# A change to a kernel

A Trainium2 kernel in Tile. Each change is traced through the code before it is run; then its result is given, and at the end why.

## The inputs

From the reference program:

~~~python
kernel_name = 'mk_gnn_resnorm_d1_gnn_r8_99b27d'
_drawn_inputs = setup_inputs
def setup_inputs(seed: int=0):
    np.random.seed(seed)
    _w = jnp.asarray
    def _rec_inputs():
        import jax
        import jax.numpy as jnp
        _gk = jax.random.key(seed)
        x = -0.0003713 + 1 * jax.random.normal(jax.random.fold_in(_gk, 1), (6250, 128), jnp.float32)
        _s = jax.random.randint(jax.random.fold_in(_gk, 2), (100000,), 0, 6250, jnp.int32)
        _d = jax.random.randint(jax.random.fold_in(_gk, 3), (100000,), 0, 6250, jnp.int32)
        _loop = jnp.arange(6250, dtype=jnp.int32)
        src = jnp.concatenate([_s, _d, _loop])
        dst = jnp.concatenate([_d, _s, _loop])
        _o = jnp.argsort(dst, stable=True)
        src = src[_o]
        dst = dst[_o]
        edge_attr_128 = 5.93493e-05 + 1.00006 * jax.random.normal(jax.random.fold_in(_gk, 11), (206250, 128), jnp.float32)
        return (x, src, dst, edge_attr_128)
    x, src, dst, edge_attr_128 = _rec_inputs()
    def _L0_gnn_setup():
        import jax, jax.numpy as jnp
        import numpy as np
        N_NODES = 12500
        N_EDGES = 75000
        HIDDEN = 128
        key = jax.random.key(seed)
        ks = jax.random.split(key, 12)
        s = 0.05
        x = jax.random.normal(ks[0], (N_NODES, HIDDEN), dtype=jnp.float32)
        edge_index = jax.random.randint(ks[1], (2, N_EDGES), 0, N_NODES, dtype=jnp.int64)
        edge_features = jax.random.normal(ks[2], (N_EDGES, HIDDEN), dtype=jnp.float32)
        global_feat = jax.random.normal(ks[3], (1, HIDDEN), dtype=jnp.float32)
        W_c = jax.random.normal(ks[4], (3 * HIDDEN, HIDDEN), dtype=jnp.float32) * s
        b_c = jnp.zeros((HIDDEN,), dtype=jnp.float32)
        W1 = jax.random.normal(ks[5], (HIDDEN, HIDDEN), dtype=jnp.float32) * s
        b1 = jnp.zeros((HIDDEN,), dtype=jnp.float32)
        W2 = jax.random.normal(ks[6], (HIDDEN, HIDDEN), dtype=jnp.float32) * s
        b2 = jnp.zeros((HIDDEN,), dtype=jnp.float32)
        W3 = jax.random.normal(ks[7], (HIDDEN, HIDDEN), dtype=jnp.float32) * s
        b3 = jnp.zeros((HIDDEN,), dtype=jnp.float32)
        return {'x': x, 'edge_index': edge_index, 'edge_features': edge_features, 'global_feat': global_feat, 'W_c': W_c, 'b_c': b_c, 'W1': W1, 'b1': b1, 'W2': W2, 'b2': b2, 'W3': W3, 'b3': b3}
    _L0_gnn_all = _L0_gnn_setup()
    _L0_gnn_in = {k: v for k, v in _L0_gnn_all.items() if k in ('global_feat', 'W_c', 'b_c', 'W1', 'b1', 'W2', 'b2', 'W3', 'b3')}
    del _L0_gnn_all
    return {'x': x, 'src': src, 'dst': dst, 'edge_attr_128': edge_attr_128, 'L0_gnn_global_feat': _L0_gnn_in['global_feat'], 'L0_gnn_W_c': _L0_gnn_in['W_c'], 'L0_gnn_b_c': _L0_gnn_in['b_c'], 'L0_gnn_W1': _L0_gnn_in['W1'], 'L0_gnn_b1': _L0_gnn_in['b1'], 'L0_gnn_W2': _L0_gnn_in['W2'], 'L0_gnn_b2': _L0_gnn_in['b2'], 'L0_gnn_W3': _L0_gnn_in['W3'], 'L0_gnn_b3': _L0_gnn_in['b3']}
def setup_inputs(seed=0):
    import zlib
    import numpy as np
    out = dict(_drawn_inputs(seed))
    spreads = {'L0_gnn_b_c': (0.0, 0.8),
     'L0_gnn_b1': (0.0, 0.8),
     'L0_gnn_b2': (0.0, 0.303),
     'L0_gnn_b3': (0.0, 0.1)}
    factors = {}
    for name, (base, spread) in spreads.items():
        noise = np.random.default_rng([zlib.crc32(name.encode()), seed]).standard_normal(out[name].shape)
        drawn = base * np.exp(spread * noise) if base else spread * noise
        out[name] = jnp.asarray(drawn.astype(out[name].dtype))
    for name, factor in factors.items():
        out[name] = (out[name] * factor).astype(out[name].dtype)
    return out
~~~

## The kernel

This version passes the check below. Parts that the changes do not touch are left out, as marked.

~~~python
from contextlib import ExitStack
import concourse.bass as bass
import concourse.tile as tile
from concourse import mybir
from concourse._compat import with_exitstack
F32 = mybir.dt.float32
BF16 = mybir.dt.bfloat16
F16 = mybir.dt.float16
I32 = mybir.dt.int32
I16 = mybir.dt.int16
U8 = mybir.dt.uint8
AF = mybir.ActivationFunctionType
# ... lines 13 to 15 left out
P = 128
BL = 196
EPS = 1e-5
GROUPS = (28, 72, 124, 124, 124, 128, 124, 122)
ROOM, MIXED = 46, 8
ROOMS = (46, 40, 46)
ROWS_PER = (3.3126, 2.8437, 3.3282)
MIXED_PER = 0.5
# ... lines 24 to 26 left out
TARGETS = (1, 4, 8, 13, 18, 23, 28, 32, 34, 35)
LOAD_COLS = 16
PN = 122
STEP = 16
QUAD = 4
BLOCK = 2 * QUAD
SB = 32
PAIRS = 3
THREE = 3
MARK = 1024
FAR = float(1 << 15)
SPLIT = 112
# ... lines 39 to 46 left out
HALF = 4
SCATTER = 1.3
LOADED, CODED, COMPARED, GATHERED, SETTLED = 36.0, 21.0, 17.5, 14.0, 10.5
FIRST = 24.0
SHARE = 2
# ... lines 52 to 58 stand in the diff
SUMS = 2
ROWS = 4
BANKS = 3
TABLES = 6
# ... lines 63 to 98 stand in the diff
    W = D + 1
    groups = []
    s0 = 0
    for pairs in GROUPS:
        groups.append((s0, s0 + pairs))
        s0 += pairs
    G = len(groups)
    B_MAX = max(GROUPS)
    Q_MAX = 2 * B_MAX // QUAD
    assert Q_MAX <= 128
    STRIDE = ROOM + 2 * MIXED
    ROWS_ALL = NB * STRIDE * P
    kind = [0] + [1] * (NB - 2) + [2]
    rooms = [ROOMS[of] for of in kind]
# ... lines 113 to 115 left out
    def group_of(col):
        return next(g for g in range(G) if col <= 2 * groups[g][1])
    def sure(b, col):
        if col >= NC:
            return rooms[b]
        return max(0, int((ROWS_PER[kind[b]] * col - below(group_of(col))[0] - 2) // P))
    def sure_mixed(col):
        if col >= NC:
            return MIXED
# ... lines 125 to 153 stand in the diff
    neg_z = const.tile([P, 1], F32, name="neg_z")
    b2_c = const.tile([P, 1], F32, name="b2_c")
    neg_b2 = const.tile([P, 1], F32, name="neg_b2")
    b3_all = const.tile([P, D], F32, name="b3_all")
    rows_by = dram.tile([ROWS_ALL, ROW], F32, name="rows_by")
    totals = dram.tile([N + 2, D], F32, name="totals")
    put = {"todo": []}
    def rows_dma(out, in_):
        for _ in range(2):
            if put["todo"]:
                put["todo"].pop(0)()
        sync_dma(out, in_)
    def sync_dma(out, in_):
        return nc.sync.dma_start(out, in_).ins
    def blocks_of(w):
        return [(lo, hi, r) for lo, hi, r in ((0, w // P, P), (w // P, -(-w // P), w % P)) if lo < hi]
    def node_rows_of(pool, n0, n, bufs, load=sync_dma):
        t = pool.tile([P, 4, D], F32, name="x_sb", bufs=bufs)
        for lo, hi, r in blocks_of(n):
            m0 = n0 + lo * P
            load(t[:r, lo:hi, :],
                 x[m0:m0 + (hi - lo) * r, :].rearrange("(b p) d -> p b d", p=r))
        return t
    sums_p = ctx.enter_context(tc.tile_pool(name="chunks", bufs=AHEAD))
    hots = ctx.enter_context(tc.tile_pool(name="hots", bufs=4))
# ... lines 179 to 181 left out
    def small_bank():
        return ps.tile([P, 4, P], F32, name="small", bufs=2)
    with ExitStack() as phase:
        rows_p = phase.enter_context(tc.tile_pool(name="rows", bufs=ROWS))
        sort_p = phase.enter_context(tc.tile_pool(name="sort", bufs=5))
        pairs_in = phase.enter_context(tc.tile_pool(name="pairs_in", bufs=2))
        per = phase.enter_context(tc.tile_pool(name="per", bufs=2))
        keep = phase.enter_context(tc.tile_pool(name="keep", bufs=1))
        sets_p = phase.enter_context(tc.tile_pool(name="sets", bufs=1))
# ... lines 191 to 233 stand in the diff
            node = scratch("first")[:part.shape[0], :n]
            wrap = scratch("second")[:part.shape[0], :n]
            nc.vector.tensor_copy(node, part)
            nc.vector.tensor_scalar(wrap, node, 0.0, float(N), op0=ALU.is_lt, op1=ALU.mult)
            nc.vector.tensor_add(node, node, wrap)
            nc.vector.tensor_scalar(node, node, -1.0, float(N), op0=ALU.max, op1=ALU.min)
            nc.vector.tensor_scalar(wrap, node, 0.0, float(N + 1), op0=ALU.is_lt, op1=ALU.mult)
            nc.vector.tensor_add(part, node, wrap)
            return part, node, wrap
        def by_quad(t):
            return t.rearrange("p (m h c) -> p m h c", h=2, c=QUAD)
        def by_pair(t):
            return t.rearrange("p (m c h) -> p m h c", h=2, c=QUAD)
        def node_codes(g):
            s0, s1 = groups[g]
            if s1 > s0:
                a, b = 2 * s0, 2 * s1
                part, node, wrap = whole_nodes(pair_i[:, a:b], b - a)
                quot_i = wrap.bitcast(I32)
                nc.vector.tensor_scalar(quot_i, part, 1.0 / BL, 0.5 / BL - 0.5, op0=ALU.mult,
                                        op1=ALU.add)
                over = scratch("third")[:PN, :b - a]
                nc.vector.scalar_tensor_tensor(node, quot_i, -float(BL), part,
                                               op0=ALU.mult, op1=ALU.add)
                nc.vector.tensor_scalar(over, node, BL - 0.5, None, op0=ALU.is_gt)
                nc.vector.scalar_tensor_tensor(over, node, -0.5, over,
                                               op0=ALU.is_lt, op1=ALU.subtract)
                nc.vector.scalar_tensor_tensor(pair_low[:, a:b], over, float(BL), node,
                                               op0=ALU.mult, op1=ALU.add)
                if b > NF:
                    c = max(a, NF)
                    nc.vector.tensor_scalar(quot_i[:, c - a:], quot_i[:, c - a:], dump[:PN], None,
                                            op0=ALU.max)
                m = a + (b - a) // BLOCK * BLOCK
                nc.vector.tensor_tensor(by_quad(pair_block[:, a:m]), by_pair(quot_i[:, :m - a]),
                                        by_pair(over[:, :m - a]), op=ALU.subtract)
                if m < b:
                    nc.vector.tensor_sub(pair_block[:, m:b], quot_i[:, m - a:], over[:, m - a:])
        fills, scattered = [], []
        def apart(ins, mine, others, keep=()):
# ... lines 274 to 277 left out
        def fill_rows():
            todo = []
            def some(b, n, lo, hi):
                k = hi - lo
                rows = rows_by.rearrange("(s j) c -> s j c", j=STRIDE * P)[
# ... lines 283 to 309 left out
        def positions(g):
            s0, s1 = groups[g]
            steps = []
            sets = range(0, 2 * (s1 - s0), STEP)
            quads = 2 * (s1 - s0) // QUAD
# ... lines 315 to 320 left out
            def opened():
                if sets:
# ... lines 323 to 329 left out
                    own["earlier"] = per.tile([KB, 2, Q_MAX], F32, name="earlier", bufs=1)
# ... lines 331 to 334 left out
            def count_set(t):
# ... lines 336 to 338 left out
                cols = slice(2 * s0 + t, 2 * s0 + t + n)
# ... lines 340 to 398 left out
            def slot_set(t):
                small, m = small_of.pop(t), size(t) // BLOCK * BLOCK
                for lo, hi in ((0, m), (m, size(t))):
                    if lo == hi:
                        continue
                    to, of = slot_of[g][:PN, t + lo:t + hi], small[:PN, lo * NB:hi * NB]
                    if hi == m:
                        to = by_pair(to)
                        of = of.rearrange("p (m h c b) -> p m h c b", h=2, c=QUAD, b=NB)
                    else:
                        of = of.rearrange("p (t b) -> p t b", b=NB)
# ... lines 410 to 419 left out
            def all_sets2():
# ... lines 421 to 430 left out
                base = per.tile([KB, 1], F32, name="base")
# ... lines 432 to 448 left out
            def all_sets3():
# ... lines 450 to 460 left out
                v.tensor_reduce(much[:, 0:1], own["starts"][:, 1, :quads],
                                axis=mybir.AxisListType.X, op=ALU.max)
                flagged(much[:, 0:1], P + 0.5, ALU.is_gt)
                over = per.tile([KB, 2, Q_MAX], F32, name="over", bufs=1)[:, :, :quads]
                v.tensor_sub(over, total[:, :, :quads], awaited[:, :, :quads])
                v.tensor_reduce(much[:, 1:3], over, axis=mybir.AxisListType.X, op=ALU.min)
                v.tensor_reduce(much[:, 3:4], over[:, 0], axis=mybir.AxisListType.X, op=ALU.max)
                for k in range(2):
                    v.tensor_scalar(much[:, 4 + k:5 + k], awaited[:, k, 0:1], float(2 * s0 // QUAD),
# ... lines 470 to 522 left out
            def pair_set2(ts):
# ... lines 524 to 530 left out
                for h in range(2):
                    rows = slice(64 * h, 64 * h + 64)
# ... lines 533 to 553 left out
            base = 0
# ... lines 555 to 581 left out
        def visits():
            found, done, mixed_done = [], [0] * NB, [0] * NB
            def visit(order, col, b0, b1):
                of = []
                for b in (b0, b1):
                    if b is None:
                        continue
                    if b == b1 and b0 is not None:
                        to = sure_mixed(col)
# ... lines 591 to 593 left out
                    to = max(done[b], sure(b, col))
# ... lines 595 to 598 left out
            for v in range(len(TARGETS) - 1):
                for k in range(NB // 2 + v % 2):
                    to = TARGETS[v] + k * (TARGETS[v + 1] - TARGETS[v]) * 2 // NB
                    col = next(c for c in range(BLOCK, NC, BLOCK) if sure(1, c) >= min(to, TARGETS[-1]))
                    b = 2 * k - v % 2
                    visit(k, col, b if b >= 0 else None, b + 1 if b + 1 < NB else None)
            for b in range(0, NB, 2):
                visit(2 * b, NC, b, b + 1)
                if b + 2 < NB:
                    of = [(1 + h, b + 1 + h, j) for h in range(2)
# ... lines 609 to 613 left out
        def sum_steps():
# ... lines 615 to 648 left out
            def load(j):
                v, col, _, all_of = loads[j]
# ... lines 651 to 654 left out
                while q < len(all_of):
                    of, b, c = all_of[q]
# ... lines 657 to 659 left out
                for a, n, r in at:
                    ins = sync_dma(t[:, a:a + n].rearrange("p j c -> p (j c)"),
                                   rows_by[r * P:(r + n) * P, :].rearrange("(p j) c -> p (j c)", p=P))
                    late = scattered[max(0, col // 2 - LANES):col // 2] if col // 2 > awaits[0] else []
                    awaits[0] = max(awaits[0], col // 2)
                    for one in late:
                        tc.add_manual_dep(ins, one.name, SYNC, reason="every row is there")
                    apart(ins, "direct", ["scatter"], late)
            def place_in(j, q):
                all_of = loads[j][3]
                of, _, c = all_of[q]
# ... lines 671 to 674 left out
            def match(n):
                j, a, e = units_of[n]
                hot = hots.tile([P, HALF, BL], F32, name="hot")
# ... lines 678 to 691 left out
            def product(n):
                j, a, e = units_of[n]
                v, col, order, all_of = loads[j]
                t, hot = chunks[j], hots_of.pop(n)
# ... lines 696 to 698 left out
                    parts_of[v] = ps.tile([P, 2, BL], F32, name="part", bufs=SUMS)
                    met[v] = []
                part = parts_of[v]
                for q in range(a, e):
                    b = all_of[q][1]
                    first = b not in met[v]
                    met[v].append(b)
                    last = met[v].count(b) == in_visit[v].count(b)
# ... lines 707 to 714 left out
            def add():
                v, order, col, _ = pending.pop(0)
                part = parts_of.pop(v)
# ... lines 718 to 720 left out
                for bs, to in ((new, True), ([b for b in got if b not in new], False)):
# ... lines 722 to 724 left out
                    of = part[:, bs[0] - base_of[v]:bs[-1] - base_of[v] + 1].rearrange("p b n -> p (b n)")
# ... lines 726 to 731 left out
            found, load_at, match_at, product_at, freed, at = [], {}, [], {}, {}, 0.0
            opened = -1
            for n, (j, a, e) in enumerate(units_of):
                while opened < j or (opened + 1 < len(loads) and opened + 1 <= j + AHEAD - 1
                                     and opened + 1 - AHEAD in freed):
                    opened += 1
                    ready = FIRST + SCATTER * (loads[opened][1] // 2) + LAG
                    load_at[opened] = max(ready, freed.get(opened - AHEAD, 0.0))
                    found.append((load_at[opened], len(found), lambda j=opened: load(j)))
# ... lines 741 to 744 left out
                found.append((match_at[n], len(found), lambda n=n: match(n)))
                found.append((product_at[n], len(found), lambda n=n: product(n)))
# ... lines 747 to 749 left out
            def end():
                while pending:
                    add()
            found.append((at, len(found), end))
            return found
# ... lines 755 to 772 stand in the diff
                small = small_bank()
                nc.tensor.matmul(small[:, 0, :1], w_sb["w1"], c_bias, start=True, stop=True)
                nc.vector.tensor_add(z_bias, small[:, 0, :1], cols[:, 1:2])
                nc.vector.tensor_scalar(neg_z, z_bias, -1.0, None, op0=ALU.mult)
                small = small_bank()
                nc.tensor.matmul(small[:, 0, :1], w_sb["w2"], z_bias, start=True, stop=True)
                nc.vector.tensor_add(b2_c, small[:, 0, :1], cols[:, 2:3])
                nc.vector.tensor_scalar(neg_b2, b2_c, -1.0, None, op0=ALU.mult)
# ... lines 781 to 831 stand in the diff
            nc.scalar.copy(rows_at[i][:PN, :b - a, D:W], pair_low[:, a:b].unsqueeze(2))
        banks = []
        def opened_bank(closes):
            if len(banks) == BANKS:
                banks.pop(0)()
            banks.append(closes)
            return bank()[:, :THREE * W].rearrange("p (j c) -> p j c", j=THREE)
# ... lines 839 to 842 left out
        def compare(unit):
# ... lines 844 to 846 left out
            assert all((g, 2 * (c - groups[g][0] + lo + j) + n) in slots_done for j in range(m))
            hot = sort_p.tile([P, THREE, P], F32, name="sort_hot")
            hot_of[unit] = hot
            if (2 * i + n) % SHARE == 0:
                at = 2 * (c - groups[g][0] + lo) + n
                nc.vector.tensor_tensor(
                    hot[:PN, :m],
                    slot[:PN, at:at + 2 * m - 1:2].unsqueeze(2).to_broadcast([PN, m, P]),
                    slot_ps[:PN].unsqueeze(1).to_broadcast([PN, m, P]), op=ALU.is_equal)
                return
            for j in range(m):
                at = 2 * (c - groups[g][0] + lo + j) + n
                nc.scalar.activation(hot[:PN, j], by_slot[:PN], AF.Abs,
                                     bias=slot[:PN, at:at + 1], scale=-1.0)
            nc.scalar.activation(hot[:PN, :m], hot[:PN, :m], AF.Relu, bias=ones[:PN, :1],
                                 scale=-1.0)
        def gather(unit):
            i, lo, m, n = unit
            hot = hot_of.pop(unit)
            out = opened_bank(lambda: settle(unit))
            sorted_of[unit] = out
# ... lines 868 to 876 stand in the diff
            if unit not in sorted_of:
                return
            if i not in sets_at:
                sets_at[i] = pair_sets[i % SETS]
            out = sorted_of.pop(unit)
            for h in range(2):
                nc.scalar.copy(sets_at[i][64 * n:64 * n + 64, lo:lo + m, h, :W],
                               out[64 * h:64 * h + 64, :m, :])
        limits = {}
        def limit(rows):
            if rows not in limits:
                limits[rows] = nc.gpsimd.alloc_register(f"limit{rows}")
                nc.gpsimd.reg_mov(limits[rows], rows)
            return limits[rows]
        def scatter_row(i, j):
            g, c, k = pieces[i]
            assert (g, c - groups[g][0] + j) in pairs_done
            rows = sets_at[i]
            dst = rows_by.rearrange("(n two) c -> n (two c)", two=2)
            at = pair_of[g][:, c - groups[g][0] + j:c - groups[g][0] + j + 1]
            s = nc.gpsimd.indirect_dma_start(
                out=dst, out_offset=bass.IndirectOffsetOnAxis(ap=at, axis=0),
                in_=rows[:, j].rearrange("p a b -> p (a b)"), in_offset=None,
                bounds_check=limit(ROWS_ALL // 2 - 1), oob_is_err=False)
            apart(s.ins, "scatter", ["scatter"])
            if len(scattered) == FILLED_BY:
                for ins in fills:
# ... lines 904 to 992 stand in the diff
                begins.append(now)
                for j in range(k):
                    at_time.append((now, i, j))
                    now += SCATTER
                ends.append(now)
            first_at = [t for t, i, j in at_time][::LOAD_COLS // 2]
# ... lines 999 to 1013 stand in the diff
                events.append((t, len(events), step))
            def over(steps, t0, t1):
                for k, step in enumerate(steps):
                    when(t0 + (k + 0.5) / len(steps) * (t1 - t0), step)
            for i, t in enumerate(first_at):
# ... lines 1019 to 1021 left out
            for i, t in enumerate(begins):
                mine = units(i)
                for u, unit in enumerate(mine):
                    late_by = SCATTER * pieces[i][2] * u / len(mine)
                    when(t - COMPARED + late_by, lambda unit=unit: compare(unit))
                    when(t - GATHERED + late_by, lambda unit=unit: gather(unit))
# ... lines 1028 to 1034 stand in the diff
                nc.tensor.matmul(small[:1, 0, :6 * G], ones[:KB, :1], most_of, start=True, stop=True)
                many_f = per.tile([1, 1], F32, name="many_f", bufs=1)
                nc.vector.tensor_reduce(many_f, small[:1, 0, :6 * G], axis=mybir.AxisListType.X,
                                        op=ALU.add)
                nc.vector.tensor_copy(many_i, many_f)
            when(begins[last_pair], count_over)
            nodes, held = node_rows(), 0
            for g in range(G):
                mine = [q for q in range(len(pieces)) if pieces[q][0] == g]
                t0 = begins[mine[0]]
                t1 = max(ends[q] for q in mine)
                prep = []
                for k in range(g + 1 + (g > SOONER), min(G, g + 2 + (g >= SOONER))):
# ... lines 1048 to 1055 stand in the diff
                    over(part, middle, t1)
                    over(prep, t0, middle)
                else:
                    over(prep, t0 if g else 16.0, t0 + PREP * (t1 - t0))
            over(fill_rows(), *FILLS)
# ... lines 1061 to 1071 left out
    def node_layers(sums, ready):
        tiles = [(n0, min(4 * P, N - n0)) for n0 in range(0, N, 4 * P)]
        parts = [tiles[i:i + 3] for i in range(0, len(tiles) - 4, 3)]
        parts += [tiles[len(parts) * 3:-2], tiles[-2:]]
        assert sum(len(p) for p in parts) == len(tiles)
# ... lines 1077 to 1084 left out
                nc.tensor.matmul(z[:, :w], w_sb["w2"], h1.pop(n0)[:, :w], start=True, stop=True)
# ... lines 1086 to 1112 left out
                nc.tensor.matmul(y_ps[:r, q0 // P, :], h[:, q0:q0 + r], w_sb["w3"],
                                 start=True, stop=True)
# ... lines 1115 to 1158 left out
        with tc.manual_schedule(engines={ET.PE, ET.DVE, ET.Activation, ET.SP}):
            part_of = {t: k for k, part in enumerate(parts) for t in part}
            now, steps = None, list(sums)
# ... lines 1162 to 1172 left out
            for step in range(len(tiles) + 2):
                first, second, third = (tiles[k] if 0 <= k < len(tiles) else None
                                        for k in (step, step - 1, step - 2))
                if second:
                    z_of(2, *second)
                for layer, tile_ in ((1, first), (2, second)):
# ... lines 1179 to 1184 left out
                for layer, tile_ in ((1, first), (2, second)):
# ... lines 1186 to 1190 left out
                        now = open_part(parts[k])
                    last_layer(now, *third)
                    if third == parts[k][-1]:
                        norm(now, k == len(parts) - 1)
# ... lines 1195 to 1210 stand in the diff
            node = slow.tile([P, 1], F32, name="slow_node")
            wrap = slow.tile([P, 1], F32, name="slow_wrap")
            digit = slow.tile([P, 2], I32, name="slow_digit")
            digit_h = slow.tile([P, 2], BF16, name="slow_digit_h")
            v = nc.vector
            v.tensor_copy(node[:every], part[:every])
            v.tensor_scalar(wrap[:every], node[:every], 0.0, float(N), op0=ALU.is_lt, op1=ALU.mult)
            v.tensor_add(node[:every], node[:every], wrap[:every])
            v.tensor_scalar(node[:every], node[:every], -1.0, float(N), op0=ALU.max, op1=ALU.min)
            v.tensor_scalar(wrap[:every], node[:every], 0.0, float(N + 1),
                            op0=ALU.is_lt, op1=ALU.mult)
            v.tensor_add(node[:every], node[:every], wrap[:every])
            v.tensor_scalar(node[:every], node[:every], 1.0, None, op0=ALU.add)
            v.tensor_copy(part[:every], node[:every])
            v.tensor_scalar(digit[:every, 0:1], part[:every], 8, None, op0=ALU.arith_shift_right)
            v.tensor_scalar(digit[:every, 1:2], part[:every], 255, None, op0=ALU.bitwise_and)
            v.tensor_copy(digit_h[:every], digit[:every])
# ... lines 1228 to 1232 left out
            same = slow.tile([P, P], F32, name="slow_same")
# ... lines 1234 to 1240 left out
            at = slow.tile([P, 1], I32, name="slow_at")
            v.tensor_copy(sums[:every], out_ps[:every, :D])
            v.tensor_scalar(again[:every], out_ps[:every, D:W], most[:every], float(1 << 16),
                            op0=ALU.is_gt, op1=ALU.mult)
            v.tensor_add(at[:every], again[:every], node[:every])
            nc.gpsimd.indirect_dma_start(
                out=totals[:N + 2, :],
                out_offset=bass.IndirectOffsetOnAxis(ap=at[:every, :1], axis=0),
                in_=sums[:every], in_offset=None, bounds_check=N + 1, oob_is_err=False,
                compute_op=ALU.add)
        for a in range(0, N, P):
            r = min(P, N - a)
            back = slow.tile([P, D], F32, name="slow_back", bufs=2)
            nc.sync.dma_start(back[:r], totals[1 + a:1 + a + r, :])
            z = bank()
            nc.tensor.matmul(z[:, :r], back[:r], ident[:r, :r], start=True, stop=True)
# ... lines 1257 to 1277 stand in the diff
~~~

## The check

Each version is built for the chip and then run in the instruction-level simulator with its race detector on. The run must end, and the outputs must be finite and agree with the reference within bounds. A version can fail by a data race, a semaphore race, a deadlock, NaN or inf, wrong values, a read of memory that it has not written, or a refusal by the build. The simulator fills memory that was never written with NaN and refuses most reads of bytes that still belong to an earlier tile. Tile gives a tile its slot at its first write; tiles of one tag take their slots in the order in which the code first writes them, while other ready work may be reordered; a deadlock over slots is found when the kernel is built. The race detector takes semaphore waits and drains, with what follows from them, as order. Queue order serves between TensorE's matmuls and transposes, except in the row-tile case below; on another engine it does not order a compute instruction's write after an earlier compute instruction's read, whatever the distance. It also counts as data races, when nothing orders them, two engines on one PSUM bank and 32-partition quadrant, reads included; two matmuls from different row tiles of one tiling mode into one bank and quadrant; and two Pool instructions in which different Q7 cores both read or both write the same 16 partitions, the cores being counted from each operand's start partition. A wait on an engine's compute instruction covers its earlier compute instructions. Most reads of SBUF or PSUM bytes last written under another tensor's name are refused, padding included.

## Change 1, to the kernel above

~~~diff
--- before.py
+++ after.py
@@ -52,7 +52,8 @@
 PREP, LAG = 0.85, 11.0
 TOGETHER, BEHIND = 2, 1
 MATCHED, MULTIPLIED, RATE = 9.0, 1.5, 0.58
-NODES = (3, 6)
+NODES = (3, 4)
+TURNED = 2048
 APART = 3
 BATCH = 4
 SPAN = 48
@@ -63,36 +64,71 @@
 LANES = 12
 SYNC = mybir.DependencyInfo(mybir.DependencyClass.Sync, mybir.DependencyReason.DATA)
 NO_SYNC = mybir.DependencyInfo(mybir.DependencyClass.NoSync, mybir.DependencyReason.SCHED_ONLY)
+PLAIN = (("iota", BL + 1), ("part", 1), ("ident", P), ("weight", 1), ("most", 1), ("dump", 1),
+         ("by_slot", P), ("bucket_of", 7), ("quad_of", QUAD), ("twice", P // 2), ("half_p", 1),
+         ("before", P), ("awaited", 2 * (2 * max(GROUPS) // QUAD)))
+HALVES = tuple((name, P) for name in ("ident", "wide", "rank", "lower", "same", "earlier", "through",
+                                      "lower_or_all"))
+WEIGHTS = (("wc0", P), ("wc1", P), ("wc2", P), ("w1", P), ("w2", P), ("w3", P), ("b3", P), ("cols", 4))
+def tables_of(n_buckets):
+    import numpy as np
+    k, f = np.arange(P)[:, None], np.arange(P)[None, :]
+    quad, bucket = k // SB, k % SB
+    q_same, b_same = f // SB == quad, f % SB == bucket
+    first, last = bucket == 0, bucket == n_buckets - 1
+    t = {}
+    t["iota"] = np.arange(BL + 1)[None, :]
+    t["part"] = k
+    t["ident"] = k == f
+    t["weight"] = 2.0 ** (k - 64.0)
+    t["most"] = 2.5 * t["weight"]
+    t["dump"] = (k == PN - 1) * n_buckets
+    t["by_slot"] = MARK + 2 * (f % 64) + f // 64
+    rows_per = np.where(first, ROWS_PER[0], np.where(last, ROWS_PER[2], ROWS_PER[1])) * QUAD
+    mixed_per = ~first * (QUAD * MIXED_PER)
+    room = np.where(first, ROOMS[0], np.where(last, ROOMS[2], ROOMS[1])) * P + 0.5
+    t["bucket_of"] = np.concatenate([~first, 2 * last - 1, first * FAR, first, rows_per, mixed_per,
+                                     room], axis=1)
+    t["quad_of"] = (np.arange(QUAD)[None, :] == quad) * 0.5
+    t["twice"] = 2 * np.arange(P // 2)[None, :]
+    t["half_p"] = k % 64
+    t["before"] = -1.0 * ((f % SB - bucket == 1) & q_same)
+    quads = np.arange(2 * max(GROUPS) // QUAD)[None, :] + 1
+    t["awaited"] = np.concatenate([quads * rows_per, quads * mixed_per], axis=1)
+    t["wide"] = 256.0 * (k == f)
+    t["rank"] = MARK * (k == f) + (f > k)
+    t["lower"] = q_same & (f > k)
+    t["same"] = b_same
+    t["earlier"] = b_same & (f > k)
+    t["through"] = q_same & (f >= k)
+    t["lower_or_all"] = t["lower"].astype(int) + (q_same & (f % SB == 0))
+    return [np.concatenate([np.broadcast_to(np.asarray(t[n], np.float32), (P, w)) for n, w in names],
+                           axis=1) for names in (PLAIN, HALVES)]
 @with_exitstack
 def kernel_body(
     ctx: ExitStack,
     tc: tile.TileContext,
     x: bass.AP,
+    x_turned: bass.AP,
     src: bass.AP,
-    edge_attr: bass.AP,
-    global_feat: bass.AP,
-    w_c: bass.AP,
-    b_c: bass.AP,
-    w1: bass.AP,
-    b1: bass.AP,
-    w2: bass.AP,
-    b2: bass.AP,
-    w3: bass.AP,
-    b3: bass.AP,
+    edge: bass.AP,
+    weights_in: bass.AP,
+    plain_in: bass.AP,
+    half_in: bass.AP,
     out: bass.AP,
+    real_edges: int,
 ):
     nc = tc.nc
     N, D = x.shape
-    E = edge_attr.shape[0]
+    E = src.shape[0]
     assert D == P and E >= P
     NB = -(-N // BL)
     TB = sum(GROUPS)
     NC = 2 * TB
     assert NB <= SB and NB % 2 == 0
     KB = QUAD * SB
-    E0 = (PN - 1) * NC
-    NF = E - E0
-    assert 0 < NF <= NC and all(2 * pairs % BLOCK == 0 for pairs in GROUPS[:-1])
+    NF = real_edges - (PN - 1) * NC
+    assert E == PN * NC and 0 < NF <= NC and all(2 * pairs % BLOCK == 0 for pairs in GROUPS[:-1])
     assert 2 * GROUPS[-1] % QUAD == 0 and STEP % BLOCK == 0
     assert NB * STEP <= 4 * P and KB <= P
     assert 2 * BATCH * STEP + SPAN <= 4 * P and BATCH * STEP // QUAD + SPAN <= P
@@ -125,29 +161,32 @@
         return max(0, int((MIXED_PER * col - below(group_of(col))[1] - 2) // P))
     def first_chunk(b, mixed=False):
         return b * STRIDE - (2 * MIXED if mixed else 0)
-    def used(col):
-        return PN if col < NF else PN - 1
     const = ctx.enter_context(tc.tile_pool(name="const", bufs=1))
     dram = ctx.enter_context(tc.tile_pool(name="dram", bufs=1, space=bass.MemoryType.DRAM))
-    iota_f = const.tile([P, BL + 1], F32, name="iota_f")
-    part_f = const.tile([P, 1], F32, name="part_f")
+    plain = const.tile(list(plain_in.shape), F32, name="plain")
+    half = const.tile(list(half_in.shape), BF16, name="half")
+    def named(t, widths):
+        found, a = {}, 0
+        for name, w in widths:
+            found[name] = t[:, a:a + w]
+            a += w
+        assert a == t.shape[1]
+        return found
+    of_plain, of_half = named(plain, PLAIN), named(half, HALVES)
+    iota_f, part_f, ident = (of_plain[n] for n in ("iota", "part", "ident"))
+    weight, most = (of_plain[n] for n in ("weight", "most"))
+    ident_h, wide_h = (of_half[n] for n in ("ident", "wide"))
     ones = const.tile([P, P], F32, name="ones")
     ones_h = const.tile([P, P], BF16, name="ones_h")
-    ident = const.tile([P, P], F32, name="ident")
-    ident_h = const.tile([P, P], BF16, name="ident_h")
-    wide_h = const.tile([P, P], BF16, name="wide_h")
-    weight_i = const.tile([P, 1], I32, name="weight_i")
-    weight = weight_i.bitcast(F32)
     zero_c = const.tile([P, ROW - W], F32, name="zero_c")
-    most = const.tile([P, 1], F32, name="most")
     sums_t = const.tile([P, NB * BL], F32, name="sums_t")
     most_of = const.tile([KB, 6 * G], F32, name="most_of")
     many_i = const.tile([1, 1], I32, name="many_i")
     c_bias = const.tile([P, 1], F32, name="c_bias")
-    wc_sb = const.tile([P, 3, D], F32, name="wc_sb")
-    w_sb = {n: const.tile([P, D], F32, name=f"{n}_sb") for n in ("w1", "w2", "w3")}
-    cols = const.tile([P, 4], F32, name="cols")
-    b3_row = const.tile([1, D], F32, name="b3_row")
+    weights_sb = const.tile(list(weights_in.shape), F32, name="weights_sb")
+    of_weights = named(weights_sb, WEIGHTS)
+    w_sb = {n: of_weights[n] for n in ("w1", "w2", "w3")}
+    cols = of_weights["cols"]
     x_t = const.tile([P, N], F32, name="x_t")
     fold = const.tile([P, 2, D], F32, name="fold")
     z_bias = const.tile([P, 1], F32, name="z_bias")
@@ -191,43 +230,19 @@
         both_ps = ps.tile([P, 4 * P], F32, name="both_ps")
         iota_ps, slot_ps, twice_ps = (both_ps[:, a:a + w] for a, w in (
             (0, BL), (2 * P, P), (3 * P, P // 2)))
-        def shared():
-            nc.gpsimd.iota(iota_f, pattern=[[1, BL + 1]], base=0, channel_multiplier=0,
-                           allow_small_or_imprecise_dtypes=True)
-            nc.gpsimd.iota(part_f, pattern=[[0, 1]], base=0, channel_multiplier=1,
-                           allow_small_or_imprecise_dtypes=True)
-            v = nc.vector
-            v.memset(ones, 1.0)
-            v.memset(ones_h, 1.0)
-            v.memset(most_of, 0.0)
-            v.memset(zero_c, 0.0)
-            v.tensor_scalar(weight_i, part_f, 63.0, None, op0=ALU.add)
-            v.tensor_scalar(weight_i, weight_i, 23, None, op0=ALU.arith_shift_left)
-            v.tensor_scalar(most, weight, 2.5, None, op0=ALU.mult)
-            v.tensor_scalar(ident, iota_f[:, :P], part_f, None, op0=ALU.is_equal)
-            v.tensor_copy(ident_h, ident)
-            v.tensor_scalar(wide_h, ident, 256.0, None, op0=ALU.mult)
-            v.tensor_copy(iota_ps, iota_f[:, :BL])
         fill = keep.tile([P, FILL * ROW], F32, name="fill")
         pair_sets = [sets_p.tile([P, PAIRS, 2, ROW], F32, name=f"pairs{i}") for i in range(SETS)]
         pair_i = keep.tile([PN, NC], I32, name="pair_i")
         pair_block = keep.tile([PN, NC], BF16, name="pair_block")
         pair_low = pair_i.bitcast(F32)
-        dump = keep.tile([P, 1], F32, name="dump")
-        by_slot = keep.tile([P, P], F32, name="by_slot")
-        rank_h = keep.tile([PN, PN], BF16, name="rank_h")
-        lower_h = keep.tile([KB, KB], BF16, name="lower_h")
-        same_h = keep.tile([KB, KB], BF16, name="same_h")
-        earlier_h = keep.tile([KB, KB], BF16, name="earlier_h")
-        through_h = keep.tile([KB, KB], BF16, name="through_h")
-        lower_or_all_h = keep.tile([KB, KB], BF16, name="lower_or_all_h")
-        before_f = keep.tile([KB, KB], F32, name="before_f")
-        bucket_of = keep.tile([KB, 7], F32, name="bucket_of")
+        dump, by_slot, bucket_of, quad_of, twice, half_p, before_f, awaited = (
+            of_plain[n] for n in ("dump", "by_slot", "bucket_of", "quad_of", "twice", "half_p",
+                                  "before", "awaited"))
+        awaited = awaited.rearrange("p (k q) -> p k q", k=2)
+        rank_h, lower_h, same_h, earlier_h, through_h, lower_or_all_h = (
+            of_half[n] for n in ("rank", "lower", "same", "earlier", "through", "lower_or_all"))
+        rank_h = rank_h[:PN, :PN]
         enough = keep.tile([KB, Q_MAX], F32, name="enough")
-        awaited = keep.tile([KB, 2, Q_MAX], F32, name="awaited")
-        quad_of = keep.tile([KB, QUAD], F32, name="quad_of")
-        twice = keep.tile([P, P // 2], F32, name="twice")
-        half_p = keep.tile([P, 1], F32, name="half_p")
         def scratch(name):
             return per.tile([P, 4 * P], F32, name=name, bufs=1)
         def whole_nodes(part, n):
@@ -755,18 +770,13 @@
         def node_rows():
             steps = []
             def combine():
-                turn = per.tile([P, 2, D], F32, name="turn", bufs=1)
                 small = small_bank()
-                nc.tensor.matmul(small[:, 0, :1], wc_sb[:, 2, :], cols[:, 3:4],
+                nc.tensor.matmul(small[:, 0, :1], of_weights["wc2"], cols[:, 3:4],
                                  start=True, stop=True)
                 nc.vector.tensor_add(c_bias, small[:, 0, :1], cols[:, 0:1])
                 small = small_bank()
                 for k in range(2):
-                    nc.tensor.transpose(small[:, k, :], wc_sb[:, k, :], ident)
-                nc.vector.tensor_copy(turn, small[:, :2, :])
-                small = small_bank()
-                for k in range(2):
-                    nc.tensor.matmul(small[:, k, :], turn[:, k, :], w_sb["w1"],
+                    nc.tensor.matmul(small[:, k, :], of_weights[f"wc{k}"], w_sb["w1"],
                                      start=True, stop=True)
                 nc.vector.tensor_copy(fold, small[:, :2, :])
             def biases():
@@ -781,51 +791,19 @@
                 b2_all = per.tile([P, P], F32, name="b2_all", bufs=1)
                 nc.vector.tensor_scalar(b2_all, ones, b2_c, None, op0=ALU.mult)
                 small = small_bank()
-                nc.tensor.matmul(small[:, 0, :], ones[:1, :], b3_row, start=True, stop=False)
-                nc.tensor.matmul(small[:, 0, :], b2_all, w_sb["w3"], start=False, stop=True)
-                nc.vector.tensor_copy(b3_all, small[:, 0, :])
-            of = {}
-            blocks_at = list(range(0, -(-N // P), 4))
-            def span(b0):
-                return b0 * P, min(N, (b0 + 4) * P)
-            def fetch(b0):
-                n0, n1 = span(b0)
-                of[b0] = node_rows_of(per, n0, n1 - n0, 2)
-            def turn(b0):
-                turned = small_bank()
-                x_sb = of.pop(b0)
-                for b in range(b0, -(-span(b0)[1] // P)):
-                    r = min(P, N - b * P)
-                    nc.tensor.transpose(turned[:, b - b0, :r], x_sb[:r, b - b0, :], ident[:r, :r])
-                of["turn", b0] = turned
-            def turn2(b0):
-                n0, n1 = span(b0)
-                nc.vector.tensor_copy(x_t[:, n0:n1], of.pop(("turn", b0)).rearrange(
-                    "p b n -> p (b n)")[:, :n1 - n0])
-            steps += [combine, lambda: fetch(0), biases]
-            for k, b0 in enumerate(blocks_at):
-                def one(k=k, b0=b0):
-                    if k + 1 < len(blocks_at):
-                        fetch(blocks_at[k + 1])
-                    turn(b0)
-                steps += [one, lambda b0=b0: turn2(b0)]
-            return steps
+                nc.tensor.matmul(small[:, 0, :], b2_all, w_sb["w3"], start=True, stop=True)
+                nc.vector.tensor_add(b3_all, small[:, 0, :], of_weights["b3"])
+            return [combine, biases]
         pieces = [(g, t, min(PAIRS, s1 - t)) for g, (s0, s1) in enumerate(groups)
                   for t in range(s0, s1, PAIRS)]
         rows_at, sets_at = {}, {}
         def load_rows(i):
             two = rows_p.tile([P, LOAD_COLS, W], F32, name="rows")
             a, b = LOAD_COLS * i, min(LOAD_COLS * (i + 1), NC)
-            m = min(max(NF, a), b)
-            for lo, hi, r in ((a, m, PN), (m, b, PN - 1)):
-                if lo == hi:
-                    continue
-                for p0, p1 in ((0, SPLIT), (SPLIT, r)):
-                    if p0 == p1:
-                        continue
-                    rows_dma(two[p0:p1, lo - a:hi - a, :D],
-                             bass.AP(edge_attr.tensor, edge_attr.offset + (p0 * NC + lo) * D,
-                                     [[NC * D, p1 - p0], [D, hi - lo], [1, D]]))
+            for p0, p1 in ((0, SPLIT), (SPLIT, PN)):
+                rows_dma(two[p0:p1, :b - a, :].rearrange("p c d -> p (c d)"),
+                         bass.AP(edge.tensor, edge.offset + (p0 * NC + a) * W,
+                                 [[NC * W, p1 - p0], [1, (b - a) * W]]))
             rows_at[i] = two
         def code_rows(i):
             a, b = LOAD_COLS * i, min(LOAD_COLS * (i + 1), NC)
@@ -868,9 +846,8 @@
             for j in range(m):
                 at = 2 * (lo + j) + n
                 col = 2 * pieces[i][1] + at
-                r = used(col)
-                nc.tensor.matmul(out[:, j, :], hot[:r, j],
-                                 rows_at[col // LOAD_COLS][:r, col % LOAD_COLS, :],
+                nc.tensor.matmul(out[:, j, :], hot[:PN, j],
+                                 rows_at[col // LOAD_COLS][:PN, col % LOAD_COLS, :],
                                  start=True, stop=True)
         def settle(unit):
             i, lo, m, n = unit
@@ -904,89 +881,32 @@
                     tc.add_manual_dep(s.ins, ins.name, SYNC, reason="filled before")
             apart(s.ins, "scatter", ["direct"], fills if len(scattered) == FILLED_BY else [])
             scattered.append(s.ins)
-        bucket_at = {}
-        def tables():
-            v = nc.vector
-            def cmp(out, in_, s, op, op1=None, s1=None):
-                v.tensor_scalar(out, in_, s, s1, op0=op, **({"op1": op1} if op1 else {}))
-            part = part_f[:KB]
-            at = per.tile([KB, 6], F32, name="at_k", bufs=1)
-            bucket_at["at"] = at
-            for q in range(1, QUAD):
-                cmp(at[:, q:q + 1], part, q * SB - 0.5, ALU.is_gt)
-            v.tensor_add(at[:, 0:1], at[:, 1:2], at[:, 2:3])
-            for q in range(3, QUAD):
-                v.tensor_add(at[:, 0:1], at[:, 0:1], at[:, q:q + 1])
-            cmp(at[:, 4:5], at[:, 0:1], -float(SB), ALU.mult)
-            v.tensor_add(at[:, 4:5], at[:, 4:5], part)
-            quad, bucket = at[:, 0:1], at[:, 4:5]
-            flat = scratch("first")
-            q_row, b_row = (flat[:, 128 * k:128 * k + KB] for k in range(2))
-            wide = scratch("second")
-            q_same, b_same, later, earlier = (wide[:KB, 128 * k:128 * k + KB] for k in range(4))
-            for q in range(QUAD):
-                v.memset(q_row[:, q * SB:(q + 1) * SB], float(q))
-                v.tensor_copy(b_row[:, q * SB:(q + 1) * SB], iota_f[:, :SB])
-            cmp(q_same, q_row[:KB], quad, ALU.is_equal)
-            cmp(b_same, b_row[:KB], bucket, ALU.is_equal)
-            v.tensor_copy(same_h, b_same)
-            cmp(later, iota_f[:KB, :KB], part, ALU.is_gt)
-            v.tensor_mul(lower_h, q_same, later)
-            v.tensor_mul(earlier_h, b_same, later)
-            v.tensor_add(through_h, lower_h, ident_h[:KB, :KB])
-            cmp(later, b_row[:KB], bucket, ALU.subtract, ALU.is_equal, 1.0)
-            v.scalar_tensor_tensor(before_f, later, -1.0, q_same, op0=ALU.mult, op1=ALU.mult)
-            v.scalar_tensor_tensor(earlier, b_row[:KB], 0.0, q_same, op0=ALU.is_equal, op1=ALU.mult)
-            v.tensor_add(lower_or_all_h, lower_h, earlier)
-        def more_tables():
-            v = nc.vector
-            def cmp(out, in_, s, op, op1=None, s1=None):
-                v.tensor_scalar(out, in_, s, s1, op0=op, **({"op1": op1} if op1 else {}))
-            at = bucket_at["at"]
-            quad, bucket = at[:, 0:1], at[:, 4:5]
-            first, nz, last = bucket_of[:, 3:4], bucket_of[:, 0:1], at[:, 5:6]
-            cmp(first, bucket, 0.5, ALU.is_lt)
-            cmp(nz, bucket, 0.5, ALU.is_gt)
-            cmp(last, bucket, NB - 1.5, ALU.is_gt)
-            cmp(bucket_of[:, 1:2], last, 2.0, ALU.mult, ALU.add, -1.0)
-            cmp(bucket_of[:, 2:3], first, FAR, ALU.mult)
-            for to, plain, of in ((4, QUAD * ROWS_PER[1], [QUAD * (r - ROWS_PER[1]) for r in ROWS_PER]),
-                                  (6, ROOMS[1] * P + 0.5, [float((r - ROOMS[1]) * P) for r in ROOMS])):
-                to = bucket_of[:, to:to + 1]
-                cmp(to, first, of[0], ALU.mult, ALU.add, plain)
-                v.scalar_tensor_tensor(to, last, of[2], to, op0=ALU.mult, op1=ALU.add)
-            cmp(bucket_of[:, 5:6], nz, QUAD * MIXED_PER, ALU.mult)
-            v.memset(enough, float(2 * ROOM * P))
-            for k in range(2):
-                cmp(awaited[:, k], iota_f[:KB, 1:Q_MAX + 1], bucket_of[:, 4 + k:5 + k], ALU.mult)
-            cmp(quad_of, iota_f[:KB, :QUAD], quad, ALU.is_equal, ALU.mult, 0.5)
-            cmp(half_p, part_f, 63.5, ALU.is_gt, ALU.mult, -64.0)
-            v.tensor_add(half_p, half_p, part_f)
-            cmp(twice, iota_f[:, :64], 2.0, ALU.mult)
-            cmp(by_slot[:, :64], twice, float(MARK), ALU.add)
-            cmp(by_slot[:, 64:], twice, float(MARK + 1), ALU.add)
-            v.tensor_copy(slot_ps, by_slot)
-            v.tensor_copy(twice_ps, twice)
-            cmp(rank_h, iota_f[:PN, :PN], part_f[:PN], ALU.is_equal, ALU.mult, float(MARK))
-            before = scratch("first")[:PN, :PN]
-            cmp(before, iota_f[:PN, :PN], part_f[:PN], ALU.is_gt)
-            v.tensor_add(rank_h, rank_h, before)
         ET = mybir.EngineType
         with tc.manual_schedule(engines={ET.PE, ET.DVE, ET.Activation, ET.SP}):
+            by_part = src.rearrange("(p t) -> p t", p=PN)
+            def src_cols(a, b):
+                for p0, p1 in ((0, SPLIT), (SPLIT, PN)):
+                    sync_dma(pair_i[p0:p1, a:b], by_part[p0:p1, a:b])
+            first_cols = 2 * GROUPS[0]
+            src_cols(0, first_cols)
+            nc.scalar.dma_start(plain, plain_in)
+            nc.scalar.dma_start(half, half_in)
             nc.scalar.add_instruction(mybir.InstLoadActFuncSet(
                 name=nc.get_next_instruction_name(), act_func_set_id=TABLES))
+            nc.vector.memset(ones_h, 1.0)
+            nc.vector.memset(enough, float(2 * ROOM * P))
+            nc.vector.memset(zero_c, 0.0)
+            nc.vector.memset(most_of, 0.0)
+            nc.vector.memset(ones, 1.0)
             nc.gpsimd.memset(fill, -1.0)
-            nc.vector.memset(pair_i[96:PN, NF:], 0)
-            by_part = src[:E0].rearrange("(p t) -> p t", p=PN - 1)
-            for p0, p1 in ((0, SPLIT), (SPLIT, PN - 1)):
-                sync_dma(pair_i[p0:p1], by_part[p0:p1])
-            sync_dma(pair_i[PN - 1:PN, :NF], src[E0:].rearrange("(o t) -> o t", o=1))
-            shared()
-            nc.vector.tensor_scalar(dump, part_f, PN - 1.5, float(NB), op0=ALU.is_gt, op1=ALU.mult)
             for pairs in pair_sets:
                 nc.scalar.copy(pairs.rearrange("p a b c -> p (a b) c")[:, :, W:],
                                zero_c.unsqueeze(1).to_broadcast([P, 2 * PAIRS, ROW - W]))
-            tables()
+            def tables():
+                nc.vector.tensor_copy(iota_ps, iota_f[:, :BL])
+            def more_tables():
+                nc.vector.tensor_copy(slot_ps, by_slot)
+                nc.vector.tensor_copy(twice_ps, twice)
             begins, ends, at_time = [], [], []
             now = FIRST
             for i, (_, _, k) in enumerate(pieces):
@@ -999,15 +919,14 @@
             early = [i for i, t in enumerate(first_at) if t < LOADED]
             last_pair = len(pieces) - 1
             load_rows(early[0])
+            src_cols(first_cols, NC)
             for i in early[1:]:
                 load_rows(i)
             def weights():
-                sync_dma(wc_sb, w_c.rearrange("(k p) d -> p k d", p=P))
-                for name, w in (("w1", w1), ("w2", w2), ("w3", w3)):
-                    sync_dma(w_sb[name], w)
-                for i, v in enumerate((b_c, b1, b2, global_feat.rearrange("o d -> (o d)"))):
-                    sync_dma(cols[:, i:i + 1], v.rearrange("(p o) -> p o", o=1))
-                sync_dma(b3_row, b3.rearrange("(o d) -> o d", o=1))
+                sync_dma(weights_sb, weights_in)
+                for a in range(0, N, TURNED):
+                    b = min(N, a + TURNED)
+                    sync_dma(x_t[:, a:b], x_turned[:, a:b])
             assert G > 6
             events = []
             def when(t, step):
@@ -1028,7 +947,7 @@
                     when(t - SETTLED + late_by, lambda unit=unit: settle(unit))
             for t, i, j in at_time:
                 when(t, lambda i=i, j=j: scatter_row(i, j))
-            over([more_tables, lambda: node_codes(0)] + positions(0), -8.0, FIRST - 19.0)
+            over([lambda: node_codes(0), tables] + positions(0) + [], -8.0, FIRST - 19.0)
             when(100.0, weights)
             def count_over():
                 small = small_bank()
@@ -1048,8 +967,6 @@
                     prep += [lambda k=k: node_codes(k)] + positions(k)
                 if NODES[0] <= g < NODES[1]:
                     upto = len(nodes)
-                    if g + 1 < NODES[1]:
-                        upto = 3 + (upto - 3) * (g + 1 - NODES[0]) // (NODES[1] - NODES[0]) // 2 * 2
                     part = nodes[held:upto]
                     held = upto
                     middle = t0 + PREP * (t1 - t0)
@@ -1195,16 +1112,16 @@
     node_layers(rest, lambda: summed["to"])
     slow = ctx.enter_context(tc.tile_pool(name="slow", bufs=1))
     with tc.If(many > 0):
-        every = max(k for k in range(1, P + 1) if E % k == 0)
+        every = max(k for k in range(1, P + 1) if real_edges % k == 0)
         zeros = slow.tile([P, D], F32, name="zeros")
         nc.vector.memset(zeros, 0.0)
         for a in range(0, N + 2, P):
             b = min(N + 2, a + P)
             nc.sync.dma_start(totals[a:b, :], zeros[:b - a])
-        with tc.For_i(0, E // every, 1) as i:
+        with tc.For_i(0, real_edges // every, 1) as i:
             rows = slow.tile([P, W], F32, name="slow_rows")
             part = slow.tile([P, 1], I32, name="slow_part")
-            nc.sync.dma_start(rows[:every, :D], edge_attr[bass.ds(i * every, every), :])
+            nc.sync.dma_start(rows[:every, :D], edge.rearrange("(e w) -> e w", w=W)[bass.ds(i * every, every), :D])
             nc.sync.dma_start(part[:every], src[bass.ds(i * every, every)].rearrange(
                 "(p o) -> p o", o=1))
             nc.vector.tensor_copy(rows[:every, D:W], weight[:every])
@@ -1257,21 +1174,40 @@
             nc.vector.tensor_copy(sums_t[:, a:a + r], z[:, :r])
         node_layers([], lambda: NB * BL)
 _PRE = "L0_gnn_"
-_INS = ["x", "src", "edge_attr_128"] + [
-    _PRE + n for n in ("global_feat", "W_c", "b_c", "W1", "b1", "W2", "b2", "W3", "b3")]
+def laid_out(inputs):
+    import ml_dtypes
+    import numpy as np
+    def get(name):
+        return np.ascontiguousarray(inputs[name])
+    def of(name):
+        return get(_PRE + name)
+    x, src, edge = get("x"), get("src"), get("edge_attr_128")
+    nc_all = 2 * sum(GROUPS)
+    rows = np.zeros((PN * nc_all, P + 1), np.float32)
+    rows[:edge.shape[0], :P] = edge
+    nodes = np.zeros(PN * nc_all, np.int32)
+    nodes[:src.shape[0]] = src
+    wc = of("W_c").reshape(3, P, P)
+    plain, half = tables_of(-(-x.shape[0] // BL))
+    cols = np.stack([of("b_c"), of("b1"), of("b2"), of("global_feat").reshape(P)], axis=1)
+    weights = np.concatenate([wc[0].T, wc[1].T, wc[2], of("W1"), of("W2"), of("W3"),
+                              np.broadcast_to(of("b3")[None, :], (P, P)), cols], axis=1)
+    return {"x": x, "x_turned": np.ascontiguousarray(x.T), "src": nodes, "edge": rows.reshape(-1),
+            "weights": np.ascontiguousarray(weights), "plain": plain,
+            "half": half.astype(ml_dtypes.bfloat16)}, src.shape[0]
 def kernel(**inputs):
     import numpy as np
     import concourse.bacc as bacc
     from concourse.bass_utils import run_bass_kernel_spmd
     nc = bacc.Bacc("TRN2", target_bir_lowering=False, num_devices=1)
     arrays, args = {}, []
-    for name in _INS:
-        a = np.ascontiguousarray(inputs[name])
+    laid, real_edges = laid_out(inputs)
+    for name, a in laid.items():
         arrays[f"in_{name}"] = a
         args.append(nc.dram_tensor(f"in_{name}", a.shape, mybir.dt.from_np(a.dtype),
                                    kind="ExternalInput").ap())
     args.append(nc.dram_tensor("out_0", inputs["x"].shape, F32, kind="ExternalOutput").ap())
     with tile.TileContext(nc) as tc:
-        kernel_body(tc, *args)
+        kernel_body(tc, *args, real_edges)
     r = run_bass_kernel_spmd(nc, [arrays], core_ids=[0])
     return r.results[0]["out_0"]
~~~

### Trace

1. Hunks in order.
   - Constants: NODES becomes (3, 4); TURNED is new.
   - `tables_of` builds PLAIN and HALVES on the host. The signature takes `x_turned`, a padded flat `edge`, `weights_in`, `plain_in` and `half_in`. E is now the padded count.
   - `const` pool: `plain`, `half` and `weights_sb` replace many small tiles.
   - `shared()` is removed; the `keep` tiles become slices.
   - `combine`/`biases` lose the transposes, and the x turning steps go.
   - `load_rows` loads all W columns; `gather` uses PN rows.
   - Old `tables`/`more_tables` go. New short ones copy into `iota_ps`, `slot_ps` and `twice_ps`, which are parts of the PSUM tile `both_ps`.
   - `src_cols`, scalar-queue loads and memsets are reordered.
   - `weights` loads `weights_sb` and `x_t`.
   - The first `over(...)` list changes.
   - The slow path uses `real_edges`; `laid_out` is new.

2. Sizes. GROUPS sums to 846, so NC = 1692 and PN * NC = 122 * 1692 = 206424. NF = 206250 - 121 * 1692 = 1518, within 0 < 1518 <= 1692. `assert E == PN * NC` holds, because `nodes` is made that long. NB = 32, and KB = QUAD * SB = 128.

3. PLAIN widths: 197+1+128+1+1+1+128+7+4+64+1+128+128 = 789 columns, 3156 bytes. HALVES: 8 * 128 bf16, 2048 bytes. WEIGHTS: 7 * 128 + 4 = 900 columns, matching the concatenation of seven 128-wide blocks and four columns. Each replaces tiles of about the same total, and the x rows and `turn` leave `per`; space is no concern.

4. Do the table values match the removed code?
   - weight: (k + 63) << 23 is 2^(k-64), the same.
   - `rank`: 1024 on the diagonal plus f > k, exact in bf16.
   - `before`: -1 where f % 32 - bucket == 1 in the same quad, the same.
   - `through` is f >= k in the quad, which is lower plus identity.
   - `bucket_of` columns 0 to 6: not first, 2*last-1, first*FAR, first, rows, mixed, room; the same order.
   - `awaited`: 64 quads times columns 4 and 5, Q_MAX = 64.
   - `by_slot`: f = 0 gives 1024, f = 63 gives 1150, f = 64 gives 1025, as before.
   - `half_p` is k % 64. `dump` is 32 at partition 121; only `[:PN]` is read in `node_codes`.

   All agree.

5. Do the padding edges contaminate sums? Partition 121, columns 1518 to 1691, has src 0 and rows of zeros. `load_rows` writes zeros in column D too, and `code_rows` then copies `pair_low` into `D:W`. Node 0 has low part 0, so the coded column is 0. Any hot match adds zeros. The block is raised to 32 by `dump`. The DMA and the scalar copy overlap in column D within one tile, and Tile orders tracked writes. This closes.

6. `load_rows` last trip: LOAD_COLS 16, 1692 = 105 * 16 + 12, so b - a = 12. The destination `two[p0:p1, :12, :]` is a contiguous 1548 elements, and the source run is 12 * 129 = 1548. The end at p = 121 is 121*1692*129 + 1692*129, exactly the array's length. In bounds.

7. `combine`: lhsT `wc0` is W_c[0] transposed, so the product is W_c[0] @ w1, as after the old transpose. `wc2` is untransposed, as the bias matmul had it. `biases`: the b3 broadcast is added on Vector with only one PSUM input; legal.

8. Are weights present in time? `when(100.0, weights)`. Group 3 begins at about 24 + 1.3 * (28+72+124) = 315, and with NODES (3, 4) `nodes[0:2]` runs there, both steps. `x_t` is loaded in four runs (0, 2048, 4096, 6144 to 6250) before `node_layers`. Closed.

9. Source nodes: `src_cols(0, 56)` precedes `node_codes(0)`, which takes a = 0, b = 56. The rest is loaded after the first rows. Each DMA covers partitions 0:112 and 112:122. Tile tracks the reads. The slow path divides 206250 by 125, giving 1650 trips, and views `edge` as 129-wide rows of which it takes 128. It stays in range.

10. Who writes the PSUM views? `both_ps` is `[P, 4 * P]`, one 2048-byte bank: `iota_ps` columns 0:196, `slot_ps` 256:384, `twice_ps` 384:448. In the old version, `shared()` wrote `iota_ps` by `v.tensor_copy(iota_ps, iota_f[:, :BL])`, and `more_tables` wrote `slot_ps` and `twice_ps`; the call was `over([more_tables, lambda: node_codes(0)] + positions(0), ...)`.

11. In the new version the definitions are `def tables(): nc.vector.tensor_copy(iota_ps, ...)` and `def more_tables():` with the copies `nc.vector.tensor_copy(slot_ps, by_slot)` and `nc.vector.tensor_copy(twice_ps, twice)`. The list is now `over([lambda: node_codes(0), tables] + positions(0) + [], -8.0, FIRST - 19.0)`. `tables` is called there. Is `more_tables` called anywhere? The removed line held its printed call, and the trailing `+ []` adds nothing. No added line names it again. An unprinted line is unchanged from the old version, where the call in the removed line already did the work; no printed line shows another.

12. Does anything read `slot_ps`? `compare`, when `(2 * i + n) % SHARE == 0` with SHARE = 2, so n = 0 for every piece: `slot_ps[:PN].unsqueeze(1).to_broadcast([PN, m, P])` as an input of a Vector `tensor_tensor`. For unit i = 0, n = 0 this comes at begins[0] - COMPARED = 24 - 17.5 = 6.5. Columns 256:384 of `both_ps` have had no write: `tables` covers 0:196 only, and no matmul is seen to write this tile. The SBUF source `by_slot` is filled by the DMA, but the copy into PSUM is not issued. So the first such compare reads bytes never written, on every schedule. The unwritten fill is NaN; an `is_equal` against it would give 0, hence a later symptom of wrong sums were the read itself let through.

13. `twice_ps` has the same lack of a writer; its readers are in unprinted lines, so nothing further is claimed.

14. Other new accesses close: `plain` and `half` are loaded on the scalar queue and Tile makes readers wait; the memsets of `ones`, `zero_c`, `most_of` and `enough` precede their use.

15. Weighing: host layout, sizes and sums agree. The one fault is the missing issue of `more_tables`, certain on every schedule and met at the first Vector compare. The forecast is a read of never-written PSUM; NaN or wrong values would only follow if that read were let through.

Verdict before the run: it reads memory that it has not written, or goes out of bounds (chance of passing: 4 in 100).

### Result

The version read memory that it had not written, or went out of bounds.

~~~text
RuntimeError: Attempt to read data for psum tensor both_ps_106 (id: 1) accessed memory that's uninitialized
~~~

## Why change 1 failed

Another version passed the same check. Against the failing version:

~~~diff
--- before.py
+++ after.py
@@ -947,7 +947,8 @@
                     when(t - SETTLED + late_by, lambda unit=unit: settle(unit))
             for t, i, j in at_time:
                 when(t, lambda i=i, j=j: scatter_row(i, j))
-            over([lambda: node_codes(0), tables] + positions(0) + [], -8.0, FIRST - 19.0)
+            positions_0 = positions(0)
+            over([lambda: node_codes(0), tables] + positions_0[:12] + [more_tables] + positions_0[12:], -8.0, FIRST - 19.0)
             when(100.0, weights)
             def count_over():
                 small = small_bank()
~~~

`both_ps` is one PSUM tile of 512 fp32 columns: `iota_ps` takes 0 to 195, `slot_ps` 256 to 383, `twice_ps` 384 to 447. The new `tables` copies only `iota_f[:, :BL]` into the first part. The copies into the other two stand in `more_tables`, and the changed list `[lambda: node_codes(0), tables] + positions(0) + []` never calls it. In the earlier passing kernel, `over([more_tables, lambda: node_codes(0)] + positions(0), ...)` issued the same two copies first.

`compare` then reads `slot_ps[:PN]` in its Vector branch, from 24 - 17.5 = 6.5 on for the first piece, and the message reports a read of uninitialized `both_ps`. It does not say which columns; a left-out reader of `twice_ps` in `positions(0)`, scheduled between -8 and 5, could come first. The repair adds writes to these two parts alone and passes, so the refused read was of one of them.

The repair puts `[more_tables]` between `positions_0[:12]` and `positions_0[12:]`, so both parts are really written: a cure, not a silenced check.

The deciding rule, that unwritten memory may as a rule not be read, is the check's and the message's. A chip would be harmed too (not run): the Trainium skill's page on PSUM says nothing resets its data within a process, and a fresh one reads 0.0, so slot codes from 1024 up would be compared with zeros or leftovers.

The trace in hindsight. The forecast was right. Step 11 decided it: it found that no printed line calls `more_tables`, and step 12 showed a reader of `slot_ps` in `compare`. The counts recheck: 1692 columns, 206424 padded edges, 1518 in the last partition, 789 columns of `plain`. One claim outruns its evidence: step 15 has the fault "met at the first Vector compare", yet the message names only `both_ps`, and step 13 itself leaves the readers of `twice_ps` to left-out lines. Any that stand in `positions(0)` could read earlier than 6.5. The result settles the doubt about an unseen call: the version did read unwritten PSUM.

To carry over. When table building moves to the host and the old functions shrink to copies, check that each redefined function is still called, and that every part of a shared PSUM tile has a writer before its first reader.
